# Shared-expert hidden stage of the feed-forward phase: where the gated product is held between the multiply, the rounding and the remainder

A Trainium2 kernel in raw Bass, reviewed for correctness before it was run.

## The reference

~~~python
import numpy as np
import jax
import jax.numpy as jnp
def _softmax(x, axis=-1):
    return jax.nn.softmax(x, axis=axis)
def _gelu(x):
    return jax.nn.gelu(x, approximate=True)
def _silu(x):
    return jax.nn.silu(x)
def _sigmoid(x):
    return jax.nn.sigmoid(x)
def _layernorm(x, axis=-1, eps=1e-05):
    m = jnp.mean(x, axis=axis, keepdims=True)
    v = jnp.var(x, axis=axis, keepdims=True)
    return (x - m) / jnp.sqrt(v + eps)
def _scatter_add(tgt, idx, src, axis=0):
    return tgt.at[idx].add(src)
def _segment_sum(src, seg, n):
    return jax.ops.segment_sum(src, seg, n)
kernel_name = 'mk_decoder_postln_d1_seqx_r8_cb9560'
def setup_inputs(seed: int=0):
    np.random.seed(seed)
    _w = jnp.asarray
    def _rec_inputs():
        import jax
        import jax.numpy as jnp
        _rk = jax.random.key(seed)
        x = -0.0003929 + 0.9999 * jax.random.normal(jax.random.fold_in(_rk, 1), (32, 56, 256), jnp.float32)
        _lenS = 56 - jax.random.randint(jax.random.fold_in(_rk, 7), (32,), 0, max(1, 56 // 4) + 1, jnp.int32)
        _lenS2 = 1500 - jax.random.randint(jax.random.fold_in(_rk, 8), (32,), 0, max(1, 1500 // 4) + 1, jnp.int32)
        _ctx_1024P = jax.random.normal(jax.random.fold_in(_rk, 11), (32, 16, 128), jnp.float32)
        _ctx_1024c = jax.random.dirichlet(jax.random.fold_in(_rk, 511), 0.3 * jnp.ones((16,), jnp.float32), (32, 1500))
        _ctx_1024t = jnp.einsum('bsk,bkd->bsd', _ctx_1024c, _ctx_1024P)
        _ctx_1024t = _ctx_1024t * jax.lax.rsqrt(jnp.mean(jnp.square(_ctx_1024t)) + 1e-12) * 0.953939
        ctx_1024 = -0.000494167 + 1.00018 * (_ctx_1024t + 0.3 * jax.random.normal(jax.random.fold_in(_rk, 611), (32, 1500, 128), jnp.float32))
        _validS = jnp.arange(56)[None, :] < _lenS[:, None]
        _validS2 = jnp.arange(1500)[None, :] < _lenS2[:, None]
        _causal = jnp.tril(jnp.ones((56, 56), dtype=bool))
        mask_BxS2_bf1 = jnp.ones((32, 1500), dtype=bool)
        return (x, ctx_1024, mask_BxS2_bf1)
    x, ctx_1024, mask_BxS2_bf1 = _rec_inputs()
    def _L0_attn_setup():
        import jax, jax.numpy as jnp
        import numpy as np
        IN_FEATURES = 256
        HEAD_NUM = 64
        D = IN_FEATURES // HEAD_NUM
        SCALE = float(np.sqrt(D))
        key = jax.random.key(seed)
        ks = jax.random.split(key, 9)
        F = IN_FEATURES
        x = jax.random.normal(ks[0], (4, 128, F), dtype=jnp.float32)
        w = lambda k: jax.random.normal(k, (F, F), dtype=jnp.float32) * 0.02
        b = lambda k: jax.random.normal(k, (F,), dtype=jnp.float32) * 0.01
        return {'x': x, 'Wq': w(ks[1]), 'bq': b(ks[2]), 'Wk': w(ks[3]), 'bk': b(ks[4]), 'Wv': w(ks[5]), 'bv': b(ks[6]), 'Wo': w(ks[7]), 'bo': b(ks[8])}
    _L0_attn_all = _L0_attn_setup()
    _L0_attn_in = {k: v for k, v in _L0_attn_all.items() if k in ('Wq', 'bq', 'Wk', 'bk', 'Wv', 'bv', 'Wo', 'bo')}
    del _L0_attn_all
    def _L0_xattn_setup():
        import jax, jax.numpy as jnp
        import numpy as np
        N_HEADS = 16
        N_KV_HEADS = 8
        HEAD_DIM = 128
        D_TEXT = 256
        D_VISION = 128
        GROUPS = N_HEADS // N_KV_HEADS
        key = jax.random.key(seed)
        ks = jax.random.split(key, 6)
        B, T_text, T_vis = (4, 256, 72)
        text_hidden = jax.random.normal(ks[0], (B, T_text, D_TEXT), dtype=jnp.float32)
        vision_tokens = jax.random.normal(ks[1], (B, T_vis, D_VISION), dtype=jnp.float32)
        vision_mask = jnp.ones((B, T_vis), dtype=bool)
        s = 0.02
        Wq = jax.random.normal(ks[2], (D_TEXT, N_HEADS * HEAD_DIM), dtype=jnp.float32) * s
        Wk = jax.random.normal(ks[3], (D_VISION, N_KV_HEADS * HEAD_DIM), dtype=jnp.float32) * s
        Wv = jax.random.normal(ks[4], (D_VISION, N_KV_HEADS * HEAD_DIM), dtype=jnp.float32) * s
        Wo = jax.random.normal(ks[5], (N_HEADS * HEAD_DIM, D_TEXT), dtype=jnp.float32) * s
        return {'text_hidden': text_hidden, 'vision_tokens': vision_tokens, 'vision_mask': vision_mask, 'Wq': Wq, 'Wk': Wk, 'Wv': Wv, 'Wo': Wo}
    _L0_xattn_all = _L0_xattn_setup()
    _L0_xattn_in = {k: v for k, v in _L0_xattn_all.items() if k in ('Wq', 'Wk', 'Wv', 'Wo')}
    del _L0_xattn_all
    def _L0_ffn_setup():
        import jax, jax.numpy as jnp
        import numpy as np
        E = 8
        TOP_K = 2
        H = 256
        I_MOE = 176
        I_SH = 704
        B, S = (2, 256)
        def _moe_forward(hidden_states, router_weight, gate_up_proj, down_proj, sh_gate_w, sh_up_w, sh_down_w, shared_gate_w):
            b, s, h = hidden_states.shape
            x = hidden_states.reshape(-1, h)
            shared = jnp.einsum('ti,hi->th', jax.nn.silu(x @ sh_gate_w.T) * (x @ sh_up_w.T), sh_down_w)
            logits = x @ router_weight.T
            probs = jax.nn.softmax(logits.astype(jnp.float32), axis=-1)
            top_v, top_i = jax.lax.top_k(probs, TOP_K)
            top_v = top_v / top_v.sum(axis=-1, keepdims=True)
            combine = (jax.nn.one_hot(top_i, E, dtype=top_v.dtype) * top_v[..., None]).sum(axis=1)
            out = jnp.zeros_like(x)
            for e in range(E):
                gu = x @ gate_up_proj[e].T
                gate, up = (gu[:, :I_MOE], gu[:, I_MOE:])
                cur = jax.nn.silu(gate) * up @ down_proj[e].T
                out = out + cur * combine[:, e:e + 1]
            out = out + jax.nn.sigmoid(x @ shared_gate_w.T) * shared
            return out.reshape(b, s, h)
        key = jax.random.key(seed)
        ks = jax.random.split(key, 8)
        scale = 0.02
        return {'hidden_states': jax.random.normal(ks[0], (B, S, H), dtype=jnp.float32), 'router_weight': jax.random.normal(ks[1], (E, H), dtype=jnp.float32) * scale, 'gate_up_proj': jax.random.normal(ks[2], (E, 2 * I_MOE, H), dtype=jnp.float32) * scale, 'down_proj': jax.random.normal(ks[3], (E, H, I_MOE), dtype=jnp.float32) * scale, 'sh_gate_w': jax.random.normal(ks[4], (I_SH, H), dtype=jnp.float32) * scale, 'sh_up_w': jax.random.normal(ks[5], (I_SH, H), dtype=jnp.float32) * scale, 'sh_down_w': jax.random.normal(ks[6], (H, I_SH), dtype=jnp.float32) * scale, 'shared_gate_w': jax.random.normal(ks[7], (1, H), dtype=jnp.float32) * scale}
    _L0_ffn_all = _L0_ffn_setup()
    _L0_ffn_in = {k: v for k, v in _L0_ffn_all.items() if k in ('router_weight', 'gate_up_proj', 'down_proj', 'sh_gate_w', 'sh_up_w', 'sh_down_w', 'shared_gate_w')}
    del _L0_ffn_all
    return {'x': x, 'ctx_1024': ctx_1024, 'mask_BxS2_bf1': mask_BxS2_bf1, 'L0_attn_Wq': _L0_attn_in['Wq'], 'L0_attn_bq': _L0_attn_in['bq'], 'L0_attn_Wk': _L0_attn_in['Wk'], 'L0_attn_bk': _L0_attn_in['bk'], 'L0_attn_Wv': _L0_attn_in['Wv'], 'L0_attn_bv': _L0_attn_in['bv'], 'L0_attn_Wo': _L0_attn_in['Wo'], 'L0_attn_bo': _L0_attn_in['bo'], 'L0_xattn_Wq': _L0_xattn_in['Wq'], 'L0_xattn_Wk': _L0_xattn_in['Wk'], 'L0_xattn_Wv': _L0_xattn_in['Wv'], 'L0_xattn_Wo': _L0_xattn_in['Wo'], 'L0_ffn_router_weight': _L0_ffn_in['router_weight'], 'L0_ffn_gate_up_proj': _L0_ffn_in['gate_up_proj'], 'L0_ffn_down_proj': _L0_ffn_in['down_proj'], 'L0_ffn_sh_gate_w': _L0_ffn_in['sh_gate_w'], 'L0_ffn_sh_up_w': _L0_ffn_in['sh_up_w'], 'L0_ffn_sh_down_w': _L0_ffn_in['sh_down_w'], 'L0_ffn_shared_gate_w': _L0_ffn_in['shared_gate_w']}
def reference(x, ctx_1024, mask_BxS2_bf1, L0_attn_Wq, L0_attn_bq, L0_attn_Wk, L0_attn_bk, L0_attn_Wv, L0_attn_bv, L0_attn_Wo, L0_attn_bo, L0_xattn_Wq, L0_xattn_Wk, L0_xattn_Wv, L0_xattn_Wo, L0_ffn_router_weight, L0_ffn_gate_up_proj, L0_ffn_down_proj, L0_ffn_sh_gate_w, L0_ffn_sh_up_w, L0_ffn_sh_down_w, L0_ffn_shared_gate_w):
    import jax
    import jax.numpy as jnp
    def _L0_attn_ref(x, Wq, bq, Wk, bk, Wv, bv, Wo, bo):
        import jax, jax.numpy as jnp
        import numpy as np
        IN_FEATURES = 256
        HEAD_NUM = 64
        D = IN_FEATURES // HEAD_NUM
        SCALE = float(np.sqrt(D))
        B, S, F = x.shape
        d = D
        h = F // d
        q = x @ Wq + bq
        k = x @ Wk + bk
        v = x @ Wv + bv
        def to_heads(t):
            return t.reshape(B, S, d, h).transpose(0, 2, 1, 3)
        q, k, v = (to_heads(q), to_heads(k), to_heads(v))
        scores = jnp.einsum('bdsh,bdth->bdst', q, k) / SCALE
        weights = jax.nn.softmax(scores, axis=-1)
        feats = jnp.einsum('bdst,bdth->bdsh', weights, v)
        feats = feats.transpose(0, 2, 1, 3).reshape(B, S, F)
        return feats @ Wo + bo
    def _L0_xattn_ref(text_hidden, vision_tokens, vision_mask, Wq, Wk, Wv, Wo):
        import jax, jax.numpy as jnp
        import numpy as np
        N_HEADS = 16
        N_KV_HEADS = 8
        HEAD_DIM = 128
        D_TEXT = 256
        D_VISION = 128
        GROUPS = N_HEADS // N_KV_HEADS
        B, T_text, _ = text_hidden.shape
        T_vis = vision_tokens.shape[1]
        scale = jnp.float32(np.sqrt(HEAD_DIM))
        q = (text_hidden @ Wq).reshape(B, T_text, N_HEADS, HEAD_DIM).transpose(0, 2, 1, 3)
        k = (vision_tokens @ Wk).reshape(B, T_vis, N_KV_HEADS, HEAD_DIM).transpose(0, 2, 1, 3)
        v = (vision_tokens @ Wv).reshape(B, T_vis, N_KV_HEADS, HEAD_DIM).transpose(0, 2, 1, 3)
        k = jnp.repeat(k, GROUPS, axis=1)
        v = jnp.repeat(v, GROUPS, axis=1)
        scores = jnp.einsum('bhtd,bhsd->bhts', q, k) / scale
        mask = vision_mask[:, None, None, :]
        scores = jnp.where(mask, scores, -jnp.inf)
        attn = jax.nn.softmax(scores, axis=-1)
        attn = jnp.nan_to_num(attn, nan=0.0)
        out = jnp.einsum('bhts,bhsd->bhtd', attn, v)
        out = out.transpose(0, 2, 1, 3).reshape(B, T_text, N_HEADS * HEAD_DIM)
        return out @ Wo
    def _L0_ffn_ref(hidden_states, router_weight, gate_up_proj, down_proj, sh_gate_w, sh_up_w, sh_down_w, shared_gate_w):
        import jax, jax.numpy as jnp
        import numpy as np
        E = 8
        TOP_K = 2
        H = 256
        I_MOE = 176
        I_SH = 704
        B, S = (2, 256)
        def _moe_forward(hidden_states, router_weight, gate_up_proj, down_proj, sh_gate_w, sh_up_w, sh_down_w, shared_gate_w):
            b, s, h = hidden_states.shape
            x = hidden_states.reshape(-1, h)
            shared = jnp.einsum('ti,hi->th', jax.nn.silu(x @ sh_gate_w.T) * (x @ sh_up_w.T), sh_down_w)
            logits = x @ router_weight.T
            probs = jax.nn.softmax(logits.astype(jnp.float32), axis=-1)
            top_v, top_i = jax.lax.top_k(probs, TOP_K)
            top_v = top_v / top_v.sum(axis=-1, keepdims=True)
            combine = (jax.nn.one_hot(top_i, E, dtype=top_v.dtype) * top_v[..., None]).sum(axis=1)
            out = jnp.zeros_like(x)
            for e in range(E):
                gu = x @ gate_up_proj[e].T
                gate, up = (gu[:, :I_MOE], gu[:, I_MOE:])
                cur = jax.nn.silu(gate) * up @ down_proj[e].T
                out = out + cur * combine[:, e:e + 1]
            out = out + jax.nn.sigmoid(x @ shared_gate_w.T) * shared
            return out.reshape(b, s, h)
        return _moe_forward(hidden_states, router_weight, gate_up_proj, down_proj, sh_gate_w, sh_up_w, sh_down_w, shared_gate_w)
    x = _layernorm(x + _L0_attn_ref(x, L0_attn_Wq, L0_attn_bq, L0_attn_Wk, L0_attn_bk, L0_attn_Wv, L0_attn_bv, L0_attn_Wo, L0_attn_bo), axis=-1)
    x = _layernorm(x + _L0_xattn_ref(x, ctx_1024, mask_BxS2_bf1, L0_xattn_Wq, L0_xattn_Wk, L0_xattn_Wv, L0_xattn_Wo), axis=-1)
    x = _layernorm(x + _L0_ffn_ref(x, L0_ffn_router_weight, L0_ffn_gate_up_proj, L0_ffn_down_proj, L0_ffn_sh_gate_w, L0_ffn_sh_up_w, L0_ffn_sh_down_w, L0_ffn_shared_gate_w), axis=-1)
    return x
_drawn_inputs = setup_inputs
def setup_inputs(seed=0):
    import zlib
    import numpy as np
    out = dict(_drawn_inputs(seed))
    spreads = {}
    factors = {'L0_attn_Wq': 8.0,
     'L0_attn_bq': 8.0,
     'L0_attn_Wk': 8.0,
     'L0_attn_bk': 8.0,
     'L0_attn_Wv': 3.806,
     'L0_attn_bv': 8.0,
     'L0_attn_Wo': 3.662,
     'L0_attn_bo': 5.883,
     'L0_xattn_Wq': 8.0,
     'L0_xattn_Wk': 8.0,
     'L0_ffn_router_weight': 6.49,
     'L0_ffn_gate_up_proj': 5.668,
     'L0_ffn_down_proj': 5.681,
     'L0_ffn_sh_gate_w': 4.05,
     'L0_ffn_sh_up_w': 3.994,
     'L0_ffn_sh_down_w': 4.012,
     'L0_ffn_shared_gate_w': 8.0}
    for name, (base, spread) in spreads.items():
        noise = np.random.default_rng([zlib.crc32(name.encode()), seed]).standard_normal(out[name].shape)
        drawn = base * np.exp(spread * noise) if base else spread * noise
        out[name] = jnp.asarray(drawn.astype(out[name].dtype))
    for name, factor in factors.items():
        out[name] = (out[name] * factor).astype(out[name].dtype)
    return out
~~~

## The kernel before

This version passed the check below.

Parts that the change does not touch are left out, as marked.

~~~python
from contextlib import ExitStack
import numpy as np
import concourse.bass as bass
from concourse import mybir
ALU = mybir.AluOpType
ACT = mybir.ActivationFunctionType
AX = mybir.AxisListType
F32 = mybir.dt.float32
F32R = mybir.dt.float32r
I32 = mybir.dt.int32
BF16 = mybir.dt.bfloat16
U8 = mybir.dt.uint8
B, S, F = 32, 56, 256
KC = F // 128
PAIR = 2 * S
NPAIR = B // 2
TILES = 4
BLK = TILES * PAIR
NBLK = NPAIR // TILES
SA_HEADS, SA_D = 4, 64
SA_SCALE = 1.0 / np.sqrt(F // 64)
CTX, CD = 1500, 128
XH, XKV = 16, 8
X_SCALE = 1.0 / np.sqrt(128.0)
CH = 12
CK = CTX // CH
FILLS = 3
FW = CTX // FILLS
ROWS = XH * S
UNITS = (4, 3)
SLOTS = 4
WIDE = UNITS[0] * 128
EXPERTS, I_MOE, I_SH = 8, 176, 704
NR = EXPERTS + 1
IH = I_MOE // 2
SC = -(-I_SH // 128)
T = 128
NT = B * S // T
RT = (2 * B * S + EXPERTS * (T - 1)) // T
SHARED = ((0, 4), (4, 4), (8, 4), (12, 2))
AHEAD = 2
RP = RT + RT % 2
TABLE_AT = [0]
for width in (NT, EXPERTS * EXPERTS, 128, RP, RP, NT, NT * EXPERTS, 128):
    TABLE_AT.append(TABLE_AT[-1] + width)
EPS = 1e-5
BIG = 1e30
TOP_MIN = -1e25
RDEN_MAX = 2.0
def wait_apart(engine, held, *waits):
# ... lines 51 to 58 left out
    else:
        engine.wait_ge(semaphore, count)
def norm_stats(dve, z, stats, mv, chain, count, done):
    dve.bn_stats(out=stats, in_=z).then_inc(chain, 1)
    wait_apart(dve, done, (chain, count + 1))
    dve.bn_aggr(out=mv, in_=stats).then_inc(chain, 1)
    dve.wait_ge(chain, count + 2)
    return dve.tensor_scalar(mv[:, 1:2], mv[:, 1:2], EPS, None, ALU.add)
def phase_a(nc, D, M_hi, M_lo, q_in, cT_in):
    with ExitStack() as ctx:
        def sb(name, shape, dt=F32):
            return ctx.enter_context(nc.sbuf_tensor(name, shape, dt))
        def sem(name):
            return ctx.enter_context(nc.semaphore("a_" + name))
        bank = [ctx.enter_context(nc.psum_tensor(f"a_bank{j}", [128, 512], F32)) for j in range(8)]
# ... lines 74 to 114 left out
        A_HEADS = [slice(k, k + 4) for k in range(0, XH, 4)]
# ... lines 116 to 134 left out
        LOADS = 8
        FOLDS = XH
        QBANK = 6
        QH = XH // 2
        PARTS = len(q_stored)
        PH = XH // PARTS
# ... lines 141 to 147 left out
        def two_tiles(yT, k):
            return yT[:, :, k * 2 * PAIR:(k + 1) * 2 * PAIR]
        def take_head(engine, copy, j, h, past):
            if past >= 2 and h % PH < 2:
                engine.wait_ge(q_stored[h // PH], 16 * j)
            engine.wait_ge(q_done, XH * j + h + 1)
            copy(q_stage[:, :, h, :], bank[QBANK + h % 2][:, 0:BLK].rearrange("p (b q) -> p b q", q=S)).then_inc(
                q_taken[h % 2], 1)
        block = ctx.enter_context(nc.Block())
# ... lines 157 to 318 left out
        def _(act):
            act.wait_ge(saw_loaded, 48)
            act.copy(saw_hi[:], saw[:, 0:3]).then_inc(saw_split, 1)
            def fold_round(*folds):
                for n in folds:
                    act.wait_ge(folded, n + 1)
                    dst = (A_hi if n < FOLDS // 2 else M_hi)[:, 2 * (n % 8):2 * (n % 8) + 2, :]
                    act.copy(dst, bank[QBANK + n % 2][:].rearrange("p (a n) -> p a n", a=2)).then_inc(fold_taken, 1)
            act.wait_ge(loaded, 16 * LOADS)
            act.copy(own_q_r[:], own_q[:]).then_inc(bias_set, 1)
            act.copy(other_k_r[:], other_k[:]).then_inc(bias_set, 1)
            def block_act(i, past):
                def take(heads, folds):
# ... lines 332 to 355 left out
                for t in range(TILES):
                    act.wait_ge(eT_done, TILES * i + t + 1)
                    act.copy(eT[:, t, :], bank[4 + t % 2][0:PAIR, 0:SA_HEADS * PAIR]).then_inc(eT_taken, 1)
                    take((4 + t,) if t % 2 == 0 else (), (4 + t,))
                take((8, 10, 12, 14), range(8, FOLDS))
                for k in range(2):
                    act.wait_ge(y_turned, 2 * i + k + 1)
                    act.copy(two_tiles(yT_hi, k), turned(k)).then_inc(yT_hi_done, 1)
            every_block(act, block_act)
            for h in range(0, XH, 2):
                take_head(act, act.copy, NBLK - 1, h, 2)
        @block.vector
        def _(dve):
# ... lines 369 to 381 left out
            def block_dve(i, past):
# ... lines 383 to 393 left out
                for t in range(TILES):
# ... lines 395 to 398 left out
                    dve.tensor_scalar(shift[:, t, :], mx[:, t, :], -float(SA_SCALE), None,
                                      ALU.mult).then_inc(shift_done, 1)
                take((1,), (0,))
                for t in range(TILES):
# ... lines 403 to 405 left out
                    dve.tensor_tensor(e[:, t], e[:, t], rden[:, t, :].unsqueeze(2).to_broadcast(
                        [PAIR, SA_HEADS, PAIR]), ALU.mult).then_inc(e_normed, 1)
                    if t < 3:
                        take((3,) if t == 1 else (), (t + 1,))
# ... lines 410 to 418 left out
                for t in range(TILES):
                    n = TILES * i + t
                    if t % 2 == 0:
                        dve.wait_ge(p_done, 2 * i + t // 2 + 1)
                    dve.tensor_tensor(z[:, t, :], bank[4 + t // 2][0:PAIR, (t % 2) * F:(t % 2 + 1) * F], xb[:, t, :], ALU.add).then_inc(z_done, 1)
                    dve.wait_ge(z_done, n + 1)
                    norm_stats(dve, z[:, t, :], stats[:, t, :], mv[:, t, :], stat_chain, 2 * n, (loaded, 16)).then_inc(var_done, 1)
                take((11,), (10, 11))
                for t in range(TILES):
# ... lines 428 to 431 left out
                    dve.tensor_scalar(y[:, t, :], z[:, t, :], mv[:, t, 0:1], mv[:, t, 1:2],
                                      ALU.subtract, ALU.mult).then_inc(y_done, 1)
                take((13, 15), (12, 13, 14, 15))
                for k in range(2):
# ... lines 436 to 442 left out
        def _(pool):
            pool.wait_ge(half_set, 1)
            def split_xT(i, first=False):
# ... lines 446 to 448 left out
                wait_apart(pool, (half_set, 1), *waits)
                pool.tensor_scalar(xT_hi[:], xT[:], 1.0, 0.0, ALU.mult, ALU.add).then_inc(xT_split, 1)
                pool.wait_ge(xT_split, 2 * i + 1)
                pool.tensor_tensor(xT_lo[:], xT[:], xT_hi[:].bitcast(F32), ALU.subtract).then_inc(xT_split, 1)
# ... lines 453 to 468 left out
def phase_b(nc, D, M_hi, M_lo, q_in, cT_in):
    with ExitStack() as ctx:
        def sb(name, shape, dt=F32):
            return ctx.enter_context(nc.sbuf_tensor("b_" + name, shape, dt))
        def sem(name):
            return ctx.enter_context(nc.semaphore("b_" + name))
        def ps(name):
            return ctx.enter_context(nc.psum_tensor("b_" + name, [128, 512], F32))
# ... lines 477 to 518 left out
        CONSTS = 1
        STEPS = SLOTS * CH
        TURN_LAG = CH + 3
        PV_LAG = TURN_LAG + 2
        RDEN_AT, STORE_AT, LOAD_AT = 3, 4, 11
        SCALE_AT, ROUND_AT = 4, 5
        PROJECT_AT, NORM_AT, NORM_OUT_AT = CH + 10, CH + 11, 2 * CH + 8
        OT_OPS = 2
        TAIL = PV_LAG + 3
# ... lines 528 to 530 left out
        PUNITS = unit0[SLOTS]
        PFILLS = FILLS * PUNITS
# ... lines 533 to 665 left out
        def _(act):
            def p_round(i, n, first):
                g, w = STEPS * i + n, 128 * units(n // CH)
                act.wait_ge(turned, g + 1)
                if not (first and n < 3):
                    act.wait_ge(pv_done, g - 2)
                act.copy(pT_hi[:, n % 3, 0:w], turn_bank[n % 3][0:CK, 0:w]).then_inc(hi_done, 1)
            def exps(i, slot, u):
                act.wait_ge(shift_done, PUNITS * i + unit0[slot] + u + 1)
# ... lines 675 to 688 left out
            def oT_round(i, slot):
                b = slot // 2
                act.wait_ge(oT_done, OT_OPS * (SLOTS * i + slot + 1))
                act.copy(oT_hi[:, :, b, :], oT[:, :, b, :]).then_inc(oT_hi_done, 1)
            def exp_step(i, n, first, last=False):
                if at := lagging(i, n, 1, first, last):
# ... lines 695 to 706 left out
            def pair_act(i, first=False):
                for n in range(STEPS):
                    lag_step(i, n, first)
                    exp_step(i, n, first)
            act.copy(q_hi[:, 0, :], q_in[:]).then_inc(q_split, 1)
            act.copy(cT_hi[:, 0, :], cT_in[:]).then_inc(cT_split, 1)
            pair_act(0, first=True)
            for i in range(1, NPAIR):
# ... lines 715 to 719 left out
        def _(dve):
# ... lines 721 to 749 left out
            def scale_out(i, slot, first):
# ... lines 751 to 763 left out
                dve.scalar_tensor_tensor(oT[:, whole[0]:whole[-1] + 1, b, :],
                                         rden_all[:, par, cols].rearrange("p (h q) -> p h q", q=S), RDEN_MAX,
                                         out_bank[par][:, cols].rearrange("p (h q) -> p h q", q=S),
                                         ALU.min, ALU.mult).then_inc(oT_done, 1)
                dve.scalar_tensor_tensor(oT[:, shared, b, q0:q0 + part.stop - part.start], rden_all[:, par, part], RDEN_MAX,
                                         out_bank[par][:, part], ALU.min, ALU.mult).then_inc(oT_done, 1)
            def norm(i):
                dve.wait_ge(proj_done, i + 1)
# ... lines 772 to 775 left out
            def norm_out(i, first=False):
                dve.wait_ge(rstd_done, i + 1)
                if not first:
                    dve.wait_ge(y2_stored, 16 * i)
                dve.tensor_scalar(y2[:], z[:], mv[:, 0:1], mv[:, 1:2], ALU.subtract, ALU.mult).then_inc(y2_done, 1)
            def fill_step(i, n, first):
                for slot, m in fills_at(n):
# ... lines 783 to 812 left out
        def _(pool):
            pool.wait_ge(const_set, 1)
            def split(hi, lo, src, loaded, loads, done, free, count, i, b, first):
                n = 2 * i + b
                waits = [(loaded, 16 * loads)]
                if not first:
                    waits.append((free, count))
                wait_apart(pool, (const_set, 1), *waits)
                pool.tensor_scalar(hi[:, b, :], src, 1.0, 0.0, ALU.mult, ALU.add).then_inc(done, 1)
                pool.wait_ge(done, 2 * n + 1)
                pool.tensor_tensor(lo[:, b, :], src, hi[:, b, :].bitcast(F32), ALU.subtract).then_inc(done, 1)
            def mask_bias(i, b, first):
                n = 2 * i + b
# ... lines 826 to 828 left out
                wait_apart(pool, (const_set, 1), *waits)
                pool.tensor_scalar(mask_add[:, b, :], mask_in[:], BIG, -BIG, ALU.mult, ALU.add).then_inc(mask_ready, 1)
            def rstd(i):
                pool.wait_ge(var_done, i + 1)
# ... lines 833 to 862 left out
def phase_c(nc, D):
    with ExitStack() as ctx:
        def sb(name, shape, dt=F32, keep=ctx):
            return keep.enter_context(nc.sbuf_tensor("c_" + name, shape, dt))
        def sem(name):
            return ctx.enter_context(nc.semaphore("c_" + name))
        def ps(name):
            return ctx.enter_context(nc.psum_tensor("c_" + name, [128, 512], F32))
# ... lines 871 to 875 left out
        W_IN = 2 * KC
        H_DEEP, LAG, IN_FLIGHT, GATHERS = 3, 2, 7, 4
# ... lines 878 to 904 left out
        pick = sb("pick", [128, 2, NT, EXPERTS])
        first_of = sb("first_of", [128, NT])
        total = sb("total", [128, NT])
        weight = sb("weight", [128, 2, NT])
        sgate = sb("sgate", [128, NT])
        PAD = 8
        before = [sb(f"before{k}", [128, PAD + NT, EXPERTS]) for k in range(2)]
        place = sb("place", [128, NT, EXPERTS])
        slot_f = sb("slot_f", [128, 2, NT])
        slot = sb("slot", [128, 2, NT], I32)
        held = sb("held", [128, EXPERTS])
        over = sb("over", [128, EXPERTS, NT])
        tiles_of = sb("tiles_of", [128, EXPERTS])
        first_tile = sb("first_tile", [128, EXPERTS])
        tile_of = sb("tile_of", [128, 2, NT])
        in_tile = sb("in_tile", [128, 2, NT])
        source = sb("source", [128, RP], I32)
        reached = sb("reached", [1, RP, EXPERTS])
        count_r = sb("count_r", [1, RP])
        expert = sb("expert", [1, RP], I32)
        act_g = sb("act_g", [128, 2, 512])
        act_gu = sb("act_gu", [128, 2, 512])
        h_hi = sb("h_hi", [128, H_DEEP, 512], F32R)
        h_lo = sb("h_lo", [128, H_DEEP, 512], F32R)
        stats = sb("stats", [128, NT, 6])
        mv = sb("mv", [128, NT, 2])
        shift_by = sb("shift_by", [128, NT])
        e_rows = [e[:].rearrange("p a e n -> p (a e n)") for e in (e_spare, e_in)]
        per = KC * EXPERTS * 2 * I_MOE // F
        both = [[e_rows[n // per][:, n % per * F:(n % per + 1) * F] for n in (2 * k, 2 * k + 1)] for k in range(NT)]
        X_DEEP, Y_DEEP = 8, 4
        with ExitStack() as places_memory:
            at_tile = sb("at_tile", [128, 2, NT, RP], F32R, keep=places_memory)
            at_place = sb("at_place", [128, 2, NT, 128], F32R, keep=places_memory)
        passed = y2T[:].rearrange("p a n -> p (a n)")[:, 0:2 * NT * RP].rearrange("p (j t n) -> p j t n", j=2, t=NT)
        x_in = sb("x_in", [128, X_DEEP, F])
        xT_hi = sb("xT_hi", [128, 2, KC, T], F32R)
        xT_lo = sb("xT_lo", [128, 2, KC, T], F32R)
        silu_r = sb("silu_r", [128, 2, I_MOE])
        h_r = sb("h_r", [128, 2, I_MOE])
        hT_hi = sb("hT_hi", [IH, 2, 2, T], F32R)
        hT_lo = sb("hT_lo", [IH, 2, 2, T], F32R)
        out_r = y2T[:].rearrange("p a n -> p (a n)").rearrange("p (s n) -> p s n", n=F)
# ... lines 948 to 954 left out
        inverted = sem("inverted")
        gate_done, up_done, silu_done, gu_done = sem("gate_done"), sem("up_done"), sem("silu_done"), sem("gu_done")
        h_hi_done, h_lo_done, down_done, z_done = sem("h_hi_done"), sem("h_lo_done"), sem("down_done"), sem("z_done")
        x_loaded = [sem(f"x_loaded{k}") for k in range(X_DEEP)]
        x_turned, xT_hi_done, xT_lo_done = sem("x_turned"), sem("xT_hi_done"), sem("xT_lo_done")
# ... lines 960 to 967 left out
        CONSTS, TABLES, SETS = 2, 1, 4
        COPIED, SHIFTED, PICKED, COUNTED, PLACED = 1, 4, 16, 22, 31
        MATCHED, GATED, SOURCED, TABLE_DONE = 40, 45, 46, 49
        WHOLE, POOL_RESTS = 2, 3
        DVE_RESTS = EXPERTS - WHOLE - POOL_RESTS
        PLACES_AT, INVERT_AT = 5, 8
        EXPERTS_AT, DVE_EXPERTS_AT = 4, 9
        COMBINE_AT = (0, 1, 1, 2, 2, 2, 1, 0, 1, 1, 1, 1)
        GROUPS = ((0, 4), (4, 4), (8, 4), (12, 2))
        EXP_AT = 3
        FINISH_AT = (0, 0, 0, 0, 0, 4, 0, 0, 0, 0, 0, 4)
        RSTD_AFTER = (7, 11, NT - 1, NT - 1)
        PIECES = SC + EXPERTS
        STEPS = SC * len(SHARED)
        GA = SC * AHEAD
        HELD_COL = NT * EXPERTS
        SOURCE_COL = 256
        ORDER = [n for first, count in SHARED for n in range(first, first + count)]
# ... lines 986 to 1002 left out
        def _(sp):
# ... lines 1004 to 1007 left out
            def load_piece(p):
                (hidden, _, _), (down, _, _) = parts_of(p)
                done = w_loaded[p % IN_FLIGHT]
                if p >= IN_FLIGHT:
                    sp.wait_ge(done, 32)
                if p < SC:
                    m = rows_of(p)
                    sp.dma_start(hidden, D["sh_hidden"][:, :, 128 * p:128 * p + m]).then_inc(done, 16)
                    sp.dma_start(down, D["sh_down"][128 * p:128 * p + m].rearrange("p (a n) -> p a n", a=2)).then_inc(done, 16)
                else:
                    sp.dma_start(hidden, D["moe_hidden"][p - SC].rearrange("p (a n) -> p a n", a=KC)).then_inc(done, 16)
                    sp.dma_start(down, D["moe_down"][p - SC].rearrange("p (a n) -> p a n", a=2)).then_inc(done, 16)
            sp.dma_start(ident[:], D["ident"]).then_inc(consts_loaded, 16)
            sp.dma_start(w_route[:], D["route"]).then_inc(consts_loaded, 16)
# ... lines 1022 to 1039 left out
        def _(pe):
# ... lines 1041 to 1055 left out
            def count_places():
                pe.wait_ge(tables_loaded, 16 * TABLES)
                pe.wait_ge(route_chain, COUNTED)
                chosen = before[0]
                pe.matmul(route_bank[:, 0:HELD_COL], tri, rest[:].rearrange("p t n -> p (t n)"), start=True, stop=False)
                pe.matmul(route_bank[:, 0:HELD_COL], ones[:], chosen[:, PAD - 1:PAD - 1 + NT, :].rearrange("p t n -> p (t n)"),
                          start=False, stop=True)
                pe.matmul(route_bank[:, HELD_COL:HELD_COL + EXPERTS], ones[:], chosen[:, PAD + NT - 1, :],
                          start=True, stop=True).then_inc(ranked, 1)
            def invert():
                pe.wait_ge(route_chain, MATCHED)
                for n in range(2 * NT):
                    j, t = n // NT, n % NT
                    mm = pe.matmul(route_bank[:, SOURCE_COL:SOURCE_COL + RP], at_place[:, j, t, :], at_tile[:, j, t, :],
                                   start=(n == 0), stop=(n == 2 * NT - 1))
                mm.then_inc(inverted, 1)
            def hidden(g, up):
                b, c = g // SC, g % SC
                m, w = rows_of(c), SHARED[b][1] * T
                if b == 0:
                    pe.wait_ge(w_split, 2 * (c + 1))
                bank, free, done = ((gate_bank[g % 2], silu_done, gate_done), (up_bank[g % 2], gu_done, up_done))[up]
                if g >= 2:
                    pe.wait_ge(free, g - 1)
                if GA <= g < GA + 2:
                    pe.wait_ge(*((h_r_done, RT), (hT_lo_done, RT))[up])
                for kc in range(KC):
                    if c == 0 and not up:
                        pe.wait_ge(y2T_lo_done, KC * b + kc + 1)
                    terms = ((w_hi, y2T_hi), (w_lo, y2T_hi), (w_hi, y2T_lo))
                    for n, (a, x) in enumerate(terms):
                        mm = pe.matmul(bank[0:m, 0:w], a[:, c, KC * up + kc, 0:m], x[:, kc, cols_of(b)],
                                       start=(kc == 0 and n == 0), stop=(kc == KC - 1 and n == len(terms) - 1))
                mm.then_inc(done, 1)
            def down(g):
                b, c = g // SC, g % SC
                m = rows_of(c)
                if c == 0 and b:
                    pe.wait_ge(z_done, evacuated(b))
                if g == GA:
                    pe.wait_ge(out_r_done, RT)
                pe.wait_ge(h_lo_done, g + 1)
                count = SHARED[b][1]
                for t in range(count):
                    terms = ((h_hi, w_hi), (h_hi, w_lo), (h_lo, w_hi))
                    for n, (a, w) in enumerate(terms):
                        mm = pe.matmul(down_bank[t // 2][:, (t % 2) * F:(t % 2 + 1) * F],
                                       a[0:m, g % H_DEEP, t * T:(t + 1) * T], w[0:m, c, W_IN:, :],
                                       start=(c == 0 and t % 2 == 0 and n == 0),
                                       stop=(c == SC - 1 and t % 2 == 1 and n == len(terms) - 1), skip_group_check=True)
# ... lines 1106 to 1116 left out
            def hidden_r(s):
                if s == 0:
                    pe.wait_ge(w_split, 2 * (SC + WHOLE + POOL_RESTS))
                    pe.wait_ge(e_split, 2 * DVE_RESTS)
                    pe.wait_ge(route_chain, TABLE_DONE)
                if s < 2:
                    pe.wait_ge(silu_done, GA)
                else:
                    pe.wait_ge(h_r_done, s - 1)
                e = pe.value_load(expert[0:1, s:s + 1], min_val=0, max_val=EXPERTS - 1)
                pe.wait_ge(xT_lo_done, s + 1)
                for kc in range(KC):
                    terms = ((xT_hi, e_hi), (xT_hi, e_lo), (xT_lo, e_hi))
                    for n, (x, w) in enumerate(terms):
                        mm = pe.matmul(gate_bank[s % 2][:, 0:2 * I_MOE], x[:, s % 2, kc, :],
                                       w[:, kc, bass.ds(e, 1), :].rearrange("p a n -> p (a n)"),
                                       start=(kc == 0 and n == 0), stop=(kc == KC - 1 and n == len(terms) - 1))
                mm.then_inc(gu_r_done, 1)
                return e
            def turn_h(s):
                if s < 2:
                    pe.wait_ge(gu_done, GA)
                else:
                    pe.wait_ge(hT_lo_done, s - 1)
                pe.wait_ge(h_r_done, s + 1)
                for j in range(2):
                    mm = pe.transpose(up_bank[s % 2][0:IH, j * T:(j + 1) * T], h_r[:, s % 2, j * IH:(j + 1) * IH], ident[:])
                mm.then_inc(h_turned, 1)
            def down_r(s, e):
                if s < 2:
                    pe.wait_ge(z_done, evacuated(AHEAD))
                else:
                    pe.wait_ge(out_r_done, s - 1)
                pe.wait_ge(hT_lo_done, s + 1)
                for j in range(2):
                    terms = ((hT_hi, ed_hi), (hT_hi, ed_lo), (hT_lo, ed_hi))
                    for n, (h, w) in enumerate(terms):
                        mm = pe.matmul(down_bank[s % 2][:, 0:F], h[:, s % 2, j, :],
                                       w[:, bass.ds(e, 1), j, :].rearrange("p a n -> p (a n)"),
                                       start=(j == 0 and n == 0), stop=(j == 1 and n == len(terms) - 1))
                mm.then_inc(down_r_done, 1)
            pe.wait_ge(consts_loaded, 16 * CONSTS)
            pe.wait_ge(const_set, SETS)
            for kc in range(KC):
                turn_y2(0, kc)
            route(0)
            for g in range(GA):
                ahead = g + 1 if g + 1 < len(SHARED) else None
                hidden(g, 0)
# ... lines 1166 to 1176 left out
                if g >= LAG:
                    down(g - LAG)
            for g in range(GA - LAG, GA):
                down(g)
            turn_x(0)
# ... lines 1182 to 1191 left out
            down_r(RT - 2, experts[RT - 2])
            hidden(GA, 0)
            down_r(RT - 1, experts[RT - 1])
            hidden(GA, 1)
            for g in range(GA + 1, STEPS):
                hidden(g, 0)
                hidden(g, 1)
                if g >= GA + LAG:
                    down(g - LAG)
            for g in range(STEPS - LAG, STEPS):
                down(g)
        @block.scalar
        def _(act):
            def copy_y2T(b, kc):
# ... lines 1206 to 1208 left out
                act.wait_ge(y2_turned, KC * b + kc + 1)
                act.copy(y2T[:, kc, 0:w], turn_bank[:, 0:w]).then_inc(y2T_done, 1)
                act.copy(y2T_hi[:, kc, cols_of(b)], turn_bank[:, 0:w]).then_inc(y2T_hi_done, 1)
            def round_expert(p):
                act.wait_ge(w_loaded[p % IN_FLIGHT], 32 * (p // IN_FLIGHT + 1))
                for src, hi, lo in parts_of(p):
                    act.copy(hi, src).then_inc(e_hi_done, 1)
            def router_exp():
                act.wait_ge(route_chain, SHIFTED)
                act.activation(ex[:], logit[:], ACT.Exp).then_inc(ex_done, 1)
            def silu(g):
                b, m = g // SC, rows_of(g % SC)
                w = SHARED[b][1] * T
                if g >= 2:
                    act.wait_ge(gu_done, g - 1)
                act.wait_ge(gate_done, g + 1)
                act.activation(act_g[0:m, g % 2, 0:w], gate_bank[g % 2][0:m, 0:w], ACT.Silu).then_inc(silu_done, 1)
            def round_h(g):
                b, m = g // SC, rows_of(g % SC)
                w = SHARED[b][1] * T
                if g >= H_DEEP:
                    act.wait_ge(down_done, g - H_DEEP + 1)
                act.wait_ge(gu_done, g + 1)
                act.copy(h_hi[0:m, g % H_DEEP, 0:w], act_gu[0:m, g % 2, 0:w]).then_inc(h_hi_done, 1)
            def round_xT(s):
                if s >= 2:
                    act.wait_ge(gu_r_done, s - 1)
                act.wait_ge(x_turned, s + 1)
                act.copy(xT_hi[:, s % 2].rearrange("p a n -> p (a n)"), x_bank[s % 2][:, 0:F]).then_inc(xT_hi_done, 1)
            def silu_tile(s):
                act.wait_ge(gu_r_done, s + 1)
                if s >= 2:
                    act.wait_ge(h_r_done, s - 1)
                act.activation(silu_r[:, s % 2, :], gate_bank[s % 2][:, 0:I_MOE], ACT.Silu).then_inc(silu_r_done, 1)
            def round_hT(s):
                if s >= 2:
                    act.wait_ge(down_r_done, s - 1)
                act.wait_ge(h_turned, s + 1)
                act.copy(hT_hi[:, s % 2].rearrange("p a n -> p (a n)"), up_bank[s % 2][0:IH, 0:2 * T]).then_inc(hT_hi_done, 1)
            def take_out(s):
                if s >= Y_DEEP:
                    act.wait_ge(out_r_stored[s % Y_DEEP], 16 * (s // Y_DEEP))
                act.wait_ge(down_r_done, s + 1)
                act.copy(out_r[:, s % Y_DEEP, :], down_bank[s % 2][:, 0:F]).then_inc(out_r_done, 1)
            def finish(k):
                n = ORDER[k]
# ... lines 1255 to 1257 left out
            for kc in range(KC):
                copy_y2T(0, kc)
            for g in range(GA):
                silu(g)
                if g + 1 < len(SHARED):
# ... lines 1263 to 1289 left out
        def _(dve):
            done = 0
            def link(ins):
                nonlocal done
                done += 1
                ins.then_inc(route_chain, 1)
                dve.wait_ge(route_chain, done)
            def wide(ap):
                return ap.unsqueeze(2).to_broadcast([128, NT, EXPERTS])
# ... lines 1299 to 1338 left out
            def slots():
# ... lines 1340 to 1351 left out
                link(dve.tensor_copy(slot[:], slot_f[:]))
                assert done == PLACED
            def flat(ap):
                return ap.rearrange("p j t -> p (j t)")
            def tiles_reached():
# ... lines 1357 to 1360 left out
                link(dve.tensor_scalar(tile_of[:], tile_of[:], -1.0, None, ALU.add))
                link(dve.scalar_tensor_tensor(in_tile[:], tile_of[:], -float(T), slot_f[:], ALU.mult, ALU.add))
            def match_tiles():
                seen = passed.rearrange("p j t n -> p (j t) n")
                link(dve.tensor_tensor(seen, flat(tile_of[:]).unsqueeze(2).to_broadcast([128, 2 * NT, RP]),
                                       tile_number.unsqueeze(1).to_broadcast([128, 2 * NT, RP]), ALU.is_equal))
                for j in range(2):
                    ins = dve.tensor_tensor(at_tile[:, j], passed[:, j], token.unsqueeze(2).to_broadcast([128, NT, RP]), ALU.mult)
                    link(ins)
            def match_places(j):
                link(dve.tensor_tensor(at_place[:, j], in_tile[:, j, :].unsqueeze(2).to_broadcast([128, NT, 128]),
                                       own_slot.unsqueeze(1).to_broadcast([128, NT, 128]), ALU.is_equal))
            def sources():
                dve.wait_ge(inverted, 1)
                link(dve.tensor_copy(source[:], route_bank[:, SOURCE_COL:SOURCE_COL + RP]))
                assert done == SOURCED
            def weights():
                link(dve.tensor_tensor(total[:], best[:, 0, :], best[:, 1, :], ALU.add))
                link(dve.reciprocal(total[:], total[:]))
                link(dve.tensor_tensor(weight[:], best[:], total[:].unsqueeze(1).to_broadcast([128, 2, NT]), ALU.mult))
                link(dve.tensor_scalar(ex[:, :, EXPERTS:NR], ex[:, :, EXPERTS:NR], 1.0, None, ALU.add))
                link(dve.reciprocal(sgate[:].unsqueeze(2), ex[:, :, EXPERTS:NR]))
                assert done == GATED
            def tile_table():
                at = tile_number[0:1]
                link(dve.tensor_tensor(reached[:], at.unsqueeze(2).to_broadcast([1, RP, EXPERTS]),
                                       first_tile[0:1].unsqueeze(1).to_broadcast([1, RP, EXPERTS]), ALU.is_ge))
                link(dve.tensor_reduce(count_r[:], reached[:], AX.X, ALU.add))
                link(dve.tensor_scalar(expert[:], count_r[:], -1.0, None, ALU.add))
                assert done == TABLE_DONE
            def gated(g):
                b, m = g // SC, rows_of(g % SC)
                w = SHARED[b][1] * T
                dve.wait_ge(silu_done, g + 1)
                dve.wait_ge(up_done, g + 1)
                dve.tensor_tensor(act_gu[0:m, g % 2, 0:w], up_bank[g % 2][0:m, 0:w], act_g[0:m, g % 2, 0:w], ALU.mult).then_inc(gu_done, 1)
            def h_rest(g):
                b, m = g // SC, rows_of(g % SC)
                w = SHARED[b][1] * T
                dve.wait_ge(h_hi_done, g + 1)
                dve.tensor_tensor(h_lo[0:m, g % H_DEEP, 0:w], act_gu[0:m, g % 2, 0:w], h_hi[0:m, g % H_DEEP, 0:w].bitcast(F32),
                                  ALU.subtract).then_inc(h_lo_done, 1)
            def expert_rest(p):
                dve.wait_ge(e_hi_done, 2 * (p - SC - WHOLE + 1))
                for src, hi, lo in parts_of(p):
                    dve.tensor_tensor(lo, src, hi.bitcast(F32), ALU.subtract).then_inc(e_split, 1)
            def evacuate(b):
                dve.wait_ge(down_done, SC * (b + 1))
                for t, n in enumerate(tiles(b)):
                    out = down_bank[t // 2][:, (t % 2) * F:(t % 2 + 1) * F]
                    dve.scalar_tensor_tensor(y2[:, n, :], out, sgate[:, n:n + 1], y2[:, n, :], ALU.mult, ALU.add).then_inc(z_done, 1)
                dve.wait_ge(z_done, evacuated(b + 1))
            def x_rest(s):
                dve.wait_ge(xT_hi_done, s + 1)
                dve.tensor_tensor(xT_lo[:, s % 2].rearrange("p a n -> p (a n)"), x_bank[s % 2][:, 0:F],
                                  xT_hi[:, s % 2].rearrange("p a n -> p (a n)").bitcast(F32), ALU.subtract).then_inc(xT_lo_done, 1)
            def h_tile(s):
                dve.wait_ge(silu_r_done, s + 1)
                if s >= 2:
                    dve.wait_ge(h_turned, s - 1)
                dve.tensor_tensor(h_r[:, s % 2, :], gate_bank[s % 2][:, I_MOE:2 * I_MOE], silu_r[:, s % 2, :], ALU.mult).then_inc(h_r_done, 1)
            def hT_rest(s):
                dve.wait_ge(hT_hi_done, s + 1)
                dve.tensor_tensor(hT_lo[:, s % 2].rearrange("p a n -> p (a n)"), up_bank[s % 2][0:IH, 0:2 * T],
                                  hT_hi[:, s % 2].rearrange("p a n -> p (a n)").bitcast(F32), ALU.subtract).then_inc(hT_lo_done, 1)
            def combine(k):
                n = ORDER[k]
                dve.wait_ge(gathered[k % GATHERS], 32 * (k // GATHERS + 1))
                for j in range(2):
                    dve.scalar_tensor_tensor(y2[:, n, :], both[k][j], weight[:, j, n:n + 1], y2[:, n, :],
                                             ALU.mult, ALU.add).then_inc(added, 1)
                    dve.wait_ge(added, 2 * k + j + 1)
            def measure(k):
                norm_stats(dve, y2[:, ORDER[k], :], stats[:, k, :], mv[:, k, :], stat_chain, 2 * k, (const_set, SETS)).then_inc(var_done, 1)
            for kc in range(KC):
                y2T_rest(0, kc)
            for g in range(GA):
                if g + 1 < len(SHARED):
                    for kc in range(KC):
# ... lines 1440 to 1499 left out
        def _(pool):
            pool.wait_ge(const_set, SETS)
            def split(p):
                pool.wait_ge(w_loaded[p % IN_FLIGHT], 32 * (p // IN_FLIGHT + 1))
                for n, (src, hi, lo) in enumerate(parts_of(p)):
                    pool.tensor_scalar(hi, src, 1.0, 0.0, ALU.mult, ALU.add).then_inc(w_hi_done, 1)
                    pool.wait_ge(w_hi_done, 2 * p + n + 1)
                    pool.tensor_tensor(lo, src, hi.bitcast(F32), ALU.subtract).then_inc(w_split, 1)
# ... lines 1508 to 1527 left out
            def rstd(number):
# ... lines 1529 to 1533 left out
                pool.wait_ge(rstd_chain, 2 * number + 1)
                pool.tensor_tensor(out, mean, power, ALU.mult).then_inc(rstd_chain, 1)
                pool.wait_ge(rstd_chain, 2 * number + 2)
                pool.tensor_scalar(out, out, -1.0, 0.0, ALU.mult, ALU.add).then_inc(rstd_done, 1)
            for p in range(SC + WHOLE):
                split(p)
# ... lines 1540 to 1552 left out
def decoder_layer(nc, D):
    with ExitStack() as ctx:
        M_hi = ctx.enter_context(nc.sbuf_tensor("M_hi", [128, XH, F], F32R))
        M_lo = ctx.enter_context(nc.sbuf_tensor("M_lo", [128, XH, F], F32R))
        q_in = ctx.enter_context(nc.sbuf_tensor("q_in", [128, ROWS], F32))
        cT_in = ctx.enter_context(nc.sbuf_tensor("cT_in", [128, CTX], F32))
# ... lines 1559 to 1587 left out
def constants():
# ... lines 1589 to 1595 left out
    rank = np.tile(np.arange(EXPERTS, 0, -1), NT)
# ... lines 1597 to 1599 left out
def kernel(**inputs):
# ... lines 1601 to 1604 left out
    for name, a in {**layouts(**{k: np.asarray(v) for k, v in inputs.items()}), **constants()}.items():
        a = np.ascontiguousarray(a)
        arrays["in_" + name] = a
        D[name] = nc.dram_tensor("in_" + name, a.shape, mybir.dt.from_np(a.dtype), kind="ExternalInput").ap()
    D["y1"] = nc.dram_tensor("y1_store", (PAIR, NPAIR, F), F32, kind="Internal").ap()
    D["q"] = nc.dram_tensor("q_store", (128, B, ROWS), F32, kind="Internal").ap()
    D["rden"] = nc.dram_tensor("rden_store", (NPAIR, SLOTS, WIDE), F32, kind="Internal").ap()
    D["y2"] = nc.dram_tensor("y2_store", (B * S, F), F32, kind="Internal").ap()
    D["slots"] = nc.dram_tensor("slot_store", (RT * T, F), F32, kind="Internal").ap()
    D["out"] = nc.dram_tensor("out", (B * S, F), F32, kind="ExternalOutput").ap()
# ... lines 1615 to 1618 left out
~~~

## The change

The shared expert's gated product `silu(gate) * up` used to be written to a double-buffered SBUF tensor, `act_gu`, before it was split into a rounded part and a remainder. This version multiplies in place in the PSUM bank that already holds `up`, and both the rounding copy and the remainder subtraction read that bank. `act_gu` is dropped, which gives back 4 KiB per partition. The tensor engine now takes the bank back on `h_lo_done`, the last reader's semaphore, in place of `gu_done`.

~~~diff
--- before.py
+++ after.py
@@ -922,9 +922,8 @@
         reached = sb("reached", [1, RP, EXPERTS])
         count_r = sb("count_r", [1, RP])
         expert = sb("expert", [1, RP], I32)
         act_g = sb("act_g", [128, 2, 512])
-        act_gu = sb("act_gu", [128, 2, 512])
         h_hi = sb("h_hi", [128, H_DEEP, 512], F32R)
         h_lo = sb("h_lo", [128, H_DEEP, 512], F32R)
         stats = sb("stats", [128, NT, 6])
         mv = sb("mv", [128, NT, 2])
@@ -1073,9 +1072,9 @@
                 b, c = g // SC, g % SC
                 m, w = rows_of(c), SHARED[b][1] * T
                 if b == 0:
                     pe.wait_ge(w_split, 2 * (c + 1))
-                bank, free, done = ((gate_bank[g % 2], silu_done, gate_done), (up_bank[g % 2], gu_done, up_done))[up]
+                bank, free, done = ((gate_bank[g % 2], silu_done, gate_done), (up_bank[g % 2], h_lo_done, up_done))[up]
                 if g >= 2:
                     pe.wait_ge(free, g - 1)
                 if GA <= g < GA + 2:
                     pe.wait_ge(*((h_r_done, RT), (hT_lo_done, RT))[up])
@@ -1134,9 +1133,9 @@
                 mm.then_inc(gu_r_done, 1)
                 return e
             def turn_h(s):
                 if s < 2:
-                    pe.wait_ge(gu_done, GA)
+                    pe.wait_ge(h_lo_done, GA)
                 else:
                     pe.wait_ge(hT_lo_done, s - 1)
                 pe.wait_ge(h_r_done, s + 1)
                 for j in range(2):
@@ -1228,9 +1227,9 @@
                 w = SHARED[b][1] * T
                 if g >= H_DEEP:
                     act.wait_ge(down_done, g - H_DEEP + 1)
                 act.wait_ge(gu_done, g + 1)
-                act.copy(h_hi[0:m, g % H_DEEP, 0:w], act_gu[0:m, g % 2, 0:w]).then_inc(h_hi_done, 1)
+                act.copy(h_hi[0:m, g % H_DEEP, 0:w], up_bank[g % 2][0:m, 0:w]).then_inc(h_hi_done, 1)
             def round_xT(s):
                 if s >= 2:
                     act.wait_ge(gu_r_done, s - 1)
                 act.wait_ge(x_turned, s + 1)
@@ -1392,14 +1391,15 @@
                 b, m = g // SC, rows_of(g % SC)
                 w = SHARED[b][1] * T
                 dve.wait_ge(silu_done, g + 1)
                 dve.wait_ge(up_done, g + 1)
-                dve.tensor_tensor(act_gu[0:m, g % 2, 0:w], up_bank[g % 2][0:m, 0:w], act_g[0:m, g % 2, 0:w], ALU.mult).then_inc(gu_done, 1)
+                up = up_bank[g % 2][0:m, 0:w]
+                dve.tensor_tensor(up, up, act_g[0:m, g % 2, 0:w], ALU.mult).then_inc(gu_done, 1)
             def h_rest(g):
                 b, m = g // SC, rows_of(g % SC)
                 w = SHARED[b][1] * T
                 dve.wait_ge(h_hi_done, g + 1)
-                dve.tensor_tensor(h_lo[0:m, g % H_DEEP, 0:w], act_gu[0:m, g % 2, 0:w], h_hi[0:m, g % H_DEEP, 0:w].bitcast(F32),
+                dve.tensor_tensor(h_lo[0:m, g % H_DEEP, 0:w], up_bank[g % 2][0:m, 0:w], h_hi[0:m, g % H_DEEP, 0:w].bitcast(F32),
                                   ALU.subtract).then_inc(h_lo_done, 1)
             def expert_rest(p):
                 dve.wait_ge(e_hi_done, 2 * (p - SC - WHOLE + 1))
                 for src, hi, lo in parts_of(p):
~~~

## The check

The check is the build for the chip, then a run in the instruction-level simulator with its race detector on. The run must end, and the outputs must be finite and agree with the reference within bounds. The ways it can end:

A. it passes
B. a data race: two accesses to the same memory (SBUF, PSUM or DRAM) that nothing orders, a PSUM bank conflict among them
C. a semaphore race: a wait that different increments can meet, or an increment or clear that is not ordered with a wait and can change what the wait sees
D. deadlock or hang: instructions wait on each other for ever, whether the build finds the cycle, the simulator stops, or the run times out
E. NaN or inf turns up in an output or on the way
F. wrong values: finite, but they differ from the reference by more than the check allows
G. a read of memory that was never written or still holds another tile's data, or an access out of bounds
H. the build refuses the kernel: no space, an operand or instruction that the hardware rules do not allow, or a check of the builder such as low-precision accumulation
I. the chip stops the program with an error

## The review, before the run

**Bank lifetime (highest risk).** `up_bank[g % 2]` now passes through four accesses.
- PE fills it and increments `up_done`.
- DVE `gated(g)` waits `up_done >= g+1` and `silu_done >= g+1`, multiplies in place and increments `gu_done`.
- ACT `round_h(g)` waits `gu_done >= g+1`, reads the bank and increments `h_hi_done`.
- DVE `h_rest(g)` waits `h_hi_done >= g+1`, reads the bank and increments `h_lo_done`.

PE refills the bank at `hidden(g+2, 1)` after `pe.wait_ge(free, g - 1)`. With g+2 this is `h_lo_done >= g+1`, which is exactly `h_rest(g)`. The ACT read is covered through `h_hi_done`. DVE's own read after write is closed through ACT, so it does not rely on queue order. No two engines touch one bank unordered, and the other parity is another bank.

**Reuse by routed tiles.** `turn_h(0)` and `turn_h(1)` overwrite the up banks last used at g = 10 and 11. `pe.wait_ge(h_lo_done, GA)` with GA = 12 covers both. On return, `hidden(12, 1)` and `hidden(13, 1)` wait `hT_lo_done >= RT`. RT is 35, so the last transposes in both banks have been read. Leaving `gu_done` at either place would have been a race; both visible places were changed.

**Deadlock.** `hidden(g, 1)` now waits for `h_rest(g-2)`.
- In the same trip, `down(g-2)` already waited `h_lo_done >= g-1`, the same value. The wait only moves earlier within the trip.
- A cycle needs `h_rest(g-2)` to sit behind work that PE issues at or after `hidden(g, 1)`. The old `act_gu` had two slots, so the passing version must already run `h_rest(g-2)` before `gated(g)`.
- `round_h(g-2)` waits at most for `down(g-5)`, issued three trips earlier.
- Of PE's step g, `silu(g)` needs only `hidden(g, 0)`, which precedes `hidden(g, 1)`.
- The remaining doubt is the hidden DVE and ACT loop order around `y2T_rest`, `slots` and `sources`. A lag of zero or one trip leaves room; only a lag of two, placed after such a wait, would close a cycle.

**Tail.** For g from 14 to 23 the same argument holds; at g = 12 and 13 `down(g - 2)` has already waited for the same count, before the routed tiles. `evacuate(2)` waits for `down(17)` in trip 19, which needs `h_rest(17)` both before and after the change.

**Other buffers.**
- `act_g[g % 2]`: `silu(g)` still waits `gu_done >= g-1`, and `gated` is still its only reader. Safe.
- `h_hi` and `h_lo`, three deep: `round_h` still waits `down_done >= g-2`; `h_rest` inherits this through `h_hi_done`. Safe.
- `gate_bank`: still freed by `silu_done`, and untouched by the new code.
- `h_lo_done` has one visible producer, one increment per g, 24 in all; every wait is at or below that.

**Operands.** The in-place `tensor_tensor(up, up, act_g...)` has one PSUM input, one SBUF input and a 4-byte PSUM output. The Trainium skill's PSUM page allows VectorE at most one PSUM tensor input and 4-byte writes. `h_rest` also has one PSUM and one SBUF input, the form `hT_rest` already uses. All operands start at partition 0. Input and output patterns are identical, so the overlap is harmless.

**PSUM state.** The accumulation group ends with `stop` before DVE writes. The next group starts with `start=(kc == 0 and n == 0)`, which overwrites the DVE data whatever its bits.

**Shapes and numerics.** `m` is 128, or 64 for the last chunk; `w` is 512, or 256 for the last group. All four accesses use the same `0:m, 0:w`, so nothing unwritten is read. PSUM holds fp32, so the product, its rounding and its remainder equal the old ones.

**Memory.** Removing `act_gu` only shrinks the allocation. All three visible uses are replaced.

Least trusted: the `h_lo_done` wait in `hidden(g, 1)`, because the DVE and ACT loop bodies are not shown.

A 92%, B 2%, C 1%, D 3%, E 0.3%, F 0.5%, G 0.4%, H 0.7%, I 0.1%.

Forecast: A.

## The result

The version passed the check. It also gave the right result on a Trainium2 chip.

## Which parts matter

Each of these was run through the same check:

- the change without its part at lines 1138 to 1138 (from `pe.wait_ge(gu_done, GA)`) of the kernel before: passed the check

## Why

The shared expert's product now lives in `up_bank[g % 2]`, so one PSUM bank is filled by PE, rewritten by DVE, read by ACT and read again by DVE. The version passed the check and was right on the chip. The printed waits explain why.

**Inside one step.** PE fills the bank and increments `up_done`. `gated(g)` waits `dve.wait_ge(up_done, g + 1)`, multiplies in place and increments `gu_done`. `round_h(g)` waits `act.wait_ge(gu_done, g + 1)`. `h_rest(g)` waits `dve.wait_ge(h_hi_done, g + 1)`, so DVE's second read also follows its own write by way of ACT. No two engines hold the bank at once, and the neighbouring step uses the other bank.

**Refill two steps later.** `hidden(g, 1)` runs `pe.wait_ge(free, g - 1)` with `free` now `h_lo_done`. The value g - 1 means that `h_rest(g - 2)` is done, and that is the last reader. The small slip here would be to leave `gu_done`. PE would then know only that the multiply of step g - 2 had finished. In the printed tail loop, from g = 14 on, `down(g - LAG)` stands after `hidden(g, 1)`. At g = 14 the last `down` before it, `down(11)`, proves only `h_lo_done >= 12`, one short. By the printed waits, the copy and the subtraction of step 12 would be unordered with that refill. That variant was not run.

**Hand-over to the routed tiles.** `turn_h(0)` and `turn_h(1)` overwrite the banks last used at g = 10 and 11. GA is 12, so the new wait `h_lo_done >= GA` covers both. The run with the old `pe.wait_ge(gu_done, GA)` kept at that place also passed, so this part of the change is not needed for the check.

The code shows why. PE runs `for g in range(GA - LAG, GA):` with `down(g)` before `turn_x(0)`. `down(11)` executes `pe.wait_ge(h_lo_done, g + 1)`, which is the same `h_lo_done >= 12`.

`turn_h(0)` cannot stand earlier. It needs `h_r_done >= 1`, which goes back through `silu_r_done` and `gu_r_done` to `hidden_r(0)`. That one waits on `xT_lo_done`, and so on tile 0 having been turned. The new wait states the real last reader but repeats an order PE already has.

**Return to the shared steps.** `hidden(12, 1)` and `hidden(13, 1)` wait `hT_lo_done >= RT`, with RT = 35. The last transposes in the two banks are s = 33 and s = 34, and both have been read by then.

**No cycle.** In the tail loop PE waits at `hidden(g, 1)` for `h_rest(g - 2)`. From g = 14 on, the same trip's `down(g - 2)` waits for the same count a little later, so the wait only moves earlier in the trip; at g = 13, `down(11)` has already waited for that count. `h_rest(g - 2)` needs `round_h(g - 2)`, which needs PE's two `hidden` calls of step g - 2 and, among the `down` steps, at most `down(g - 5)`, all already issued. The run ended, so the loop bodies not printed do not close a cycle either.

**Operands and values.** Each changed DVE instruction has one PSUM input and one SBUF input, and the in-place output is fp32. The Trainium skill's page "PSUM — Partial Sum Buffer" allows one PSUM tensor input per VectorE instruction and 4-byte writes. Each shared-expert group begins with `start=(kc == 0 and n == 0)`, so DVE's leftovers in the bank are overwritten, not added to. The row and column limits are the same in all four accesses.

The evidence does not settle whether the wait in `hidden` would be caught if left unchanged, nor what the change does to speed.

## On a chip

The version was also right on a chip, so little is left open for it; for the run with the old wait at `turn_h` only the simulator result is shown. By the skill's PSUM page, two engines in the same bank and quadrant at once raise an error or give wrong data on silicon. The code's order through `down(11)` rules that out for this hand-over as well.

## The review in hindsight

The forecast was right. The step that decided it was working the refill wait out with numbers: "With g+2 this is `h_lo_done >= g+1`, which is exactly `h_rest(g)`." The deadlock argument, that the wait only moves earlier within a trip because `down(g-2)` already asks for the same count, also held.

One claim was wrong: "Leaving `gu_done` at either place would have been a race". For `turn_h` the run with the old wait passed. The claim assumed that the replaced wait was the only thing ordering PE after `h_rest(10)` and `h_rest(11)`. PE's own earlier waits were not searched for one that already implied it.

The printed loop `for g in range(GA - LAG, GA):` with `down(g)`, and the line `pe.wait_ge(h_lo_done, g + 1)` inside it, give `h_lo_done >= 12` before any routed tile is turned. For `hidden` the claim fits the code, but no run tested it.

## What to carry to other kernels

When an intermediate moves from its own buffer into the bank that fed it, every place that refills the bank must be ordered after the new last reader, for example by a wait on that reader's signal there or by an earlier wait on the same engine. Work each wait out against the step that last used that bank. Before calling a wait necessary, look for an earlier wait on the same engine that already implies it: here `down(11)` made the one at `turn_h` redundant, and the run without that part passed.
